# A change to a kernel

A Trainium2 kernel in raw Bass. Each change is traced through the code before it is run; then its result is given, and at the end why.

## The inputs

The reference program's inputs, by name, type and shape:

~~~text
x: float32 [3125, 256]
src: int32 [100000]
dst: int32 [100000]
edge_attr_128: float32 [100000, 128]
edge_weight: float32 [100000]
edge_weight_n2: float32 [100000]
L0_gnn_W1: float32 [256, 256]
L0_gnn_W2: float32 [256, 256]
L1_gnn_Wn: float32 [256, 256]
L1_gnn_bn: float32 [256]
L1_gnn_We: float32 [256, 128]
L1_gnn_be: float32 [256]
L1_gnn_attn: float32 [1, 1, 256]
L2_gnn_gamma: float32 [256]
L2_gnn_beta: float32 [256]
L2_gnn_W_in: float32 [256, 256]
L2_gnn_b_in: float32 [256]
L2_gnn_W_out: float32 [256, 256]
L2_gnn_b_out: float32 [256]
L2_gnn_W_x2i: float32 [512, 512]
L2_gnn_b_x2i: float32 [512]
L2_gnn_W_h2h: float32 [256, 512]
L3_gnn_W_conv: float32 [256, 128]
L3_gnn_b_conv: float32 [128]
L3_gnn_W_lin: float32 [128, 64]
L3_gnn_b_lin: float32 [64]
L3_gnn_W_dec1: float32 [64, 128]
L3_gnn_b_dec1: float32 [128]
L3_gnn_W_dec2: float32 [128, 256]
L3_gnn_b_dec2: float32 [256]
~~~

## The kernel

This version passes the check below. Parts that the changes do not touch are left out, as marked.

~~~python
import concourse.bass as bass
from concourse import mybir
from contextlib import ExitStack
fp32 = mybir.dt.float32
bf16 = mybir.dt.bfloat16
i32 = mybir.dt.int32
ALU = mybir.AluOpType
ACT = mybir.ActivationFunctionType
AX = mybir.AxisListType
ds = bass.ds
N = 3125
E = 100000
D = 256
DE = 128
P = 125
NB = N // P
EC = E // P
L = 128
BUCKETS = NB * NB
G = 8
RING = 4
PARTS = 4
W = G // PARTS
NC = (E + BUCKETS * (L - 1)) // L + (G - 1) * NB
NC = -(-NC // G) * G
NG = NC // G
NT = -(-NG // RING)
NGA = (NT + 1) * RING
NCA = NGA * G
F = 8
SRC, DST, WIN, WOUT, EDGE = range(5)
TS = 128
# ... lines 33 to 35 left out
class Steps:
    def __init__(self, sems, unroll, amount=1, i0=0):
        self.sems, self.unroll, self.amount, self.i0 = sems, unroll, amount, i0
    def from_turn(self, i0):
        return Steps(self.sems, self.unroll, self.amount, i0)
    def sem(self, j):
        return self.sems[j % len(self.sems)]
# ... lines 43 to 45 left out
    def after(self, eng, i, j):
        eng.wait_ge(self.sem(j), (self._count(i, j) + 1) * self.amount)
    def freed(self, eng, i, j):
        eng.wait_ge(self.sem(j), self._count(i, j) * self.amount)
class Chain:
    def __init__(self, eng, sem, start=0):
        self.eng, self.sem, self.start, self.n = eng, sem, start, 0
    def __call__(self, ins):
        self.n += 1
        ins.then_inc(self.sem, 1)
        self.eng.wait_ge(self.sem, self.start + self.n)
class Scope:
    def __init__(self, nc, ctx, tag):
        self.nc, self.ctx, self.tag = nc, ctx, tag
        self.sems = []
        self.regs = {}
    def sb(self, name, shape, dt=fp32):
        return self.ctx.enter_context(self.nc.sbuf_tensor(f"{self.tag}_{name}", shape, dt))
    def ps(self, name, shape, dt=fp32):
        return self.ctx.enter_context(self.nc.psum_tensor(f"{self.tag}_{name}", shape, dt))
    def sem(self, name):
        self.sems.append(self.ctx.enter_context(self.nc.semaphore(f"{self.tag}_{name}")))
        return self.sems[-1]
    def registers(self, eng, name):
        if (eng, name) not in self.regs:
            self.regs[eng, name] = [self.ctx.enter_context(eng.register(f"{self.tag}_{name}{n}")) for n in range(G)]
        return self.regs[eng, name]
# ... lines 73 to 80 left out
def phase_order(nc, k, src, dst, w_in, w_out, edge_attr, we, be, attn):
    ctx = ExitStack()
    with ctx:
# ... lines 84 to 98 left out
        with ExitStack() as inner:
# ... lines 100 to 118 left out
            row = a.sb("row", [1, NCA])
            rq = a.sb("rq", [1, NCA])
            pT = a.ps("pT", [128, 16, 128])
            pM = a.ps("pM", [128, 512])
            pK = a.ps("pK", [128, 512])
            pR = a.ps("pR", [128, 1024])
            loaded, consts, filled = a.sem("loaded"), a.sem("consts"), a.sem("filled")
            dve_chain, keyed, hot, turned = a.sem("dve_chain"), a.sem("keyed"), a.sem("hot"), a.sem("turned")
            copied, stored, counted, summed, m4ed = (a.sem(n) for n in ("copied", "stored", "counted", "summed", "m4ed"))
# ... lines 128 to 130 left out
            with nc.Block() as block:
# ... lines 132 to 152 left out
                def _(pool):
# ... lines 154 to 165 left out
                    nc.gpsimd.memset(k["ident"][:, :], 0.0).then_inc(pool_chain, 1)
# ... lines 167 to 169 left out
                    made(nc.gpsimd.affine_select(out=k["ident"][:, :], in_=k["ident"][:, :], compare_op=ALU.not_equal,
# ... lines 171 to 176 left out
                def _(dve):
# ... lines 178 to 184 left out
                    for raw, blk, f in ((raws, sblk, SRC), (rawd, dblk, DST)):
# ... lines 186 to 191 left out
                    for blk, oh in ((sblk, ohs), (dblk, ohd)):
                        v.tensor_tensor(oh[:, :, :], blk[:, :].unsqueeze(2).to_broadcast([P, EC, NB]),
                                        io25[:, :].unsqueeze(1).to_broadcast([P, EC, NB]), ALU.is_equal).then_inc(hot, 1)
                    dve.wait_ge(counted, 1)
                    v.tensor_copy(m4[:, :], pM[0:4 * NB, 0:4 * NB]).then_inc(m4ed, 1)
                    dve.wait_ge(summed, 1)
                    chain(v.tensor_copy(tot[:, :], pK[0:NB, 0:NB]))
                    chain(v.tensor_scalar(nch[:, :], tot[:, :], (L - 1) / 2.0, 1.0 / L, ALU.add, ALU.mult))
# ... lines 200 to 202 left out
                    chain(v.tensor_scalar(grp[:, :], inc[:, NB - 1:NB], (G - 1) / 2.0, 1.0 / G, ALU.add, ALU.mult))
# ... lines 204 to 208 left out
                    chain(v.tensor_scalar(turns[:, :], pK[0:1, 128 + NB:129 + NB], (RING - 1) / 2.0, 1.0 / RING, ALU.add, ALU.mult))
# ... lines 210 to 213 left out
                    chain(v.scalar_tensor_tensor(first[:, :], g0[:, :].to_broadcast([NB, NB]), float(G), first[:, :], ALU.mult, ALU.add))
                    chain(v.tensor_scalar(base[:, :], first[:, :], float(L), None, ALU.mult))
# ... lines 216 to 221 left out
                    for h in range(4):
                        w = NCA // 4
                        dve.wait_ge(rowed, h + 1)
                        chain(v.tensor_copy(row[:, h * w:(h + 1) * w], pR[0:1, (h % 2) * 512:(h % 2) * 512 + w]))
                        dve.sem_inc(packed, 1)
                    chain(v.tensor_scalar(row[:, :], row[:, :], -1.0, None, ALU.add))
                    chain(v.tensor_scalar(rq[:, :], row[:, :], -float(NB // 2), 1.0 / NB, ALU.add, ALU.mult))
                    chain(v.tensor_scalar(rq[:, :], rq[:, :], MAGIC, None, ALU.add))
                    chain(v.tensor_scalar(rq[:, :], rq[:, :], -MAGIC, None, ALU.add))
                    chain(v.scalar_tensor_tensor(row[:, :], rq[:, :], -float(NB), row[:, :], ALU.mult, ALU.add))
                    chain(v.tensor_scalar(k["tile_at"][:, :], row[:, :], float(TS), None, ALU.mult))
                    chain(v.tensor_scalar(k["parts_at"][SRC][:, :], row[:, :], 3.0, None, ALU.mult))
                    chain(v.tensor_scalar(k["parts_at"][DST][:, :], rq[:, :], 3.0, None, ALU.mult))
                @block.scalar
                def _(act):
# ... lines 237 to 239 left out
                    for t in range(2):
                        act.wait_ge(turned, t + 1)
                        nc.scalar.copy(keyt[:, t, :, :], pT[0:100, 8 * t:8 * t + 8, 0:P]).then_inc(copied, 1)
                @block.tensor
                def _(pe):
                    t_ = nc.tensor
                    pe.wait_ge(spread, 1)
                    for t in range(2):
                        t_.matmul(pK[0:P, 384:512], attnb[:, t, :], we_sb[:, t, :], start=(t == 0), stop=(t == 1))
                    for t in range(2):
                        ins = t_.matmul(pM[0:P, 256:257], attnb[:, t, :], bec[:, t:t + 1], start=(t == 0), stop=(t == 1))
                    ins.then_inc(vdone, 1)
                    pe.wait_ge(keyed, 1)
                    for t, what in enumerate((key, dblk)):
                        for q in range(8):
                            ins = t_.transpose(pT[0:100, 8 * t + q, 0:P], what[:, 100 * q:100 * q + 100], k["ident"][0:P, 0:P])
                        ins.then_inc(turned, 1)
                    pe.wait_ge(hot, 2)
                    t_.matmul(pM[0:4 * NB, 0:4 * NB], k["zeros_bf"][0:P, 0:4 * NB], k["zeros_bf"][0:P, 0:4 * NB],
                              start=True, stop=False, skip_group_check=True)
                    with pe.Fori(0, EC // 8) as i:
                        for j in range(2):
                            c = 8 * i + 4 * j
                            t_.matmul(pM[0:4 * NB, 0:4 * NB], ohd[:, ds(c, 4), :].rearrange("p a b -> p (a b)"),
                                      ohs[:, ds(c, 4), :].rearrange("p a b -> p (a b)"),
                                      start=False, stop=False, skip_group_check=True)
                    t_.matmul(pM[0:4 * NB, 0:4 * NB], k["zeros_bf"][0:P, 0:4 * NB], k["zeros_bf"][0:P, 0:4 * NB],
                              start=False, stop=True, skip_group_check=True).then_inc(counted, 1)
                    pe.wait_ge(m4ed, 1)
                    for j in range(4):
                        ins = t_.matmul(pK[0:NB, 0:NB], k["ident"][0:4 * NB, NB * j:NB * j + NB],
                                        m4[:, NB * j:NB * j + NB], start=(j == 0), stop=(j == 3))
                    ins.then_inc(summed, 1)
                    pe.wait_ge(grouped, 1)
                    t_.matmul(pK[0:1, 128:128 + NB + 1], grp[:, :], ptri[:, 0:NB + 1], start=True, stop=True)
                    t_.matmul(pK[0:NB, 256:257], ptri[:, 0:NB], grp[:, :], start=True, stop=True).then_inc(prefixed, 1)
                    pe.wait_ge(listed, 1)
                    for h in range(4):
# ... lines 278 to 280 left out
                        t_.matmul(pR[0:1, (h % 2) * 512:(h % 2) * 512 + w], k["ones"][0:NB, 0:1],
                                  acc[:, h * w:(h + 1) * w], start=True, stop=True).then_inc(rowed, 1)
            clear_semaphores(nc, a)
        with ExitStack() as inner:
# ... lines 285 to 301 left out
            pK = b.ps("pK", [128, 512])
            pL = b.ps("pL", [128, 2, 512])
            loaded = b.steps("loaded", 2, 2, 16)
            hot = b.steps("hot", 2, 2)
# ... lines 306 to 311 left out
            dve_chain, passed = b.sem("dve_chain"), b.sem("passed")
            slots = k["slots"].rearrange("l c f -> (l c) f")
            PER = 13
            with nc.Block() as block:
                @block.sync
                def _(sp):
# ... lines 318 to 320 left out
                    with sp.Fori(0, EC // C // 2) as i:
                        for h in range(2):
                            ranked.freed(sp, i, h)
                            hot.freed(sp, i, h)
# ... lines 325 to 329 left out
                def _(dve):
# ... lines 331 to 334 left out
                    with dve.Fori(0, EC // C // 2) as i:
                        for h in range(2):
# ... lines 337 to 345 left out
                            dve.sem_inc(hot.sem(h), 1)
# ... lines 347 to 351 left out
                            chain(v.tensor_reduce(col[:, h, :], prod[:, h, :, :], AX.X, ALU.add))
# ... lines 353 to 358 left out
                            chain(v.tensor_reduce(pos[:, h, :], hit[:, h, :, :], AX.X, ALU.add))
                            chain(v.tensor_tensor(pos[:, h, :], pos[:, h, :], rank[:, h, :], ALU.add))
                            chain(v.tensor_scalar(chk[:, h, :], pos[:, h, :], -(L - 1) / 2.0, 1.0 / L, ALU.add, ALU.mult))
                            chain(v.tensor_scalar(chk[:, h, :], chk[:, h, :], MAGIC, None, ALU.add))
                            chain(v.tensor_scalar(chk[:, h, :], chk[:, h, :], -MAGIC, None, ALU.add))
                            chain(v.scalar_tensor_tensor(pos[:, h, :], chk[:, h, :], -float(L), pos[:, h, :], ALU.mult, ALU.add))
# ... lines 365 to 380 left out
                def _(pe):
                    t_ = nc.tensor
                    t_.matmul(pK[0:NB, 0:NB], k["ident"][0:NB, 0:NB], base[:, :], start=True, stop=False,
                              skip_group_check=True).then_inc(counted, 1)
                    with pe.Fori(0, EC // C // 2) as i:
                        for h in range(2):
                            g = 2 * i + h
                            hot.after(pe, i, h)
                            placed.freed(pe, i, h)
                            for j in range(C):
                                pe.wait_ge(copied, g * C + j + 1)
                                t_.matmul(pK[0:NB, 0:NB], ohd[:, h, j, :], ohs[:, h, j, :], start=False, stop=False,
                                          skip_group_check=True).then_inc(counted, 1)
                                ins = t_.matmul(pL[0:P, h, NB * j:NB * j + NB], ohdT[:, h, j * P:(j + 1) * P], pre[:, h, j, :],
# ... lines 395 to 397 left out
                def _(pool):
                    with pool.Fori(0, EC // C // 2) as i:
                        for h in range(2):
                            placed.after(pool, i, h)
                            staged.after(pool, i, h)
                            pool.sem_inc(passed, 1)
# ... lines 404 to 410 left out
class Norm:
    CHAINED = 5
    def __init__(self, s):
        self.stats, self.mv = s.sb("stats", [P, 2, 6]), s.sb("mv", [P, 2, 2])
        self.ve, self.sd, self.rs = s.sb("ve", [P, 2]), s.sb("sd", [P, 2]), s.sb("rs", [P, 2])
        self.shifted = s.steps("shifted")
        self.rooted = s.steps("rooted")
        self.passed = s.sem("passed")
    def on_dve(self, nc, dve, chain, i, j, r, y):
        h, v = j % 2, nc.vector
        chain(v.bn_stats(self.stats[:, h, :], r))
        dve.sem_inc(self.passed, 1)
        chain(v.bn_aggr(self.mv[:, h, :], self.stats[:, h, :]))
        chain(v.tensor_scalar(self.ve[:, h:h + 1], self.mv[:, h, 1:2], EPS, None, ALU.add))
        dve.sem_inc(self.shifted.sem(j), 1)
        self.rooted.after(dve, i, j)
        chain(v.reciprocal(self.rs[:, h:h + 1], self.sd[:, h:h + 1]))
        chain(v.tensor_scalar(y, r, self.mv[:, h, 0:1], self.rs[:, h:h + 1], ALU.subtract, ALU.mult))
    def on_act(self, nc, act, i, j):
        h = j % 2
        self.shifted.after(act, i, j)
        nc.scalar.activation(self.sd[:, h:h + 1], self.ve[:, h:h + 1], ACT.Sqrt).then_inc(self.rooted.sem(j), 1)
def load_rows(sp, rows, sem):
    for tile, vector in rows:
        sp.dma_start(tile[:, :], vector.partition_broadcast(P)).then_inc(sem, 16)
def group_range(eng, k, d):
    g0 = eng.value_load(k["group_start"][0:1, ds(d, 1)], min_val=0, max_val=NG - 1)
    g1 = eng.value_load(k["group_start"][0:1, ds(d + 1, 1)], min_val=1, max_val=NG)
    return g0, g1
def tiles_of(ps):
    return ps[0:P, 0:NB * TS].rearrange("p (s q) -> p s q", q=TS)
def word(k, c, f):
# ... lines 443 to 453 stand in the diff
                         skip_group_check=True)
class Ring:
    def __init__(self, s, parts):
        self.parts = parts
        self.buf = s.sb("ring", [L, RING, len(parts), G * P], bf16)
        self.landed = [s.sem(f"landed{r}") for r in range(RING)]
        self.arrived, self.passed = s.sem("arrived"), s.sem("ring_passed")
    def on_sp(self, sp, k, read):
        hot = k["hot"]
        def load(g, j):
            for n, part in enumerate(self.parts):
                sp.dma_start(self.buf[:, j % RING, n, :], hot[ds(g, 1), :, part, :].rearrange("o p n -> (o p) n")
                             ).then_inc(self.landed[j % RING], 16)
        n = 16 * len(self.parts)
        for j in range(RING - 1):
            load(j, j)
        with sp.Fori(0, turns_of(sp, k)) as i:
            for j in range(RING):
                g = RING * i + j
                for sem in read:
                    sp.wait_ge(sem, g)
                load(g + RING - 1, j + RING - 1)
                sp.wait_ge(self.landed[j], n * i + n)
                sp.sem_inc(self.arrived, 1)
        turns = turns_of(sp, k)
        for j in range(RING - 1):
            sp.wait_ge(self.landed[j], n * turns + n)
        sp.sem_inc(self.passed, 1)
    def part(self, g, n, c0=0, c1=G):
        return self.slot(g % RING, n, c0, c1)
    def slot(self, r, n, c0, c1):
        return self.buf[:, ds(r, 1), n, c0 * P:c1 * P].rearrange("p a n -> p (a n)")
def phase_adjacency(nc, k):
    ctx = ExitStack()
    with ctx:
        s = Scope(nc, ctx, "adj")
# ... lines 490 to 499 stand in the diff
            @block.sync
            def _(sp):
                sp.dma_start(k["edges"][:, :, :], k["slots"]).then_inc(loaded, 16)
                turns = turns_of(sp, k)
                with sp.Fori(0, turns + 1) as i:
                    for j in range(RING):
                        g = RING * i + j
                        sp.wait_ge(hot, g + 1)
                        sp.dma_start(k["hot"][ds(g, 1)].rearrange("o p t n -> (o p) (t n)"),
                                     ring[:, j, :, :].rearrange("p t n -> p (t n)")).then_inc(saved[j], 16)
                turns = turns_of(sp, k)
                for j in range(RING):
                    sp.wait_ge(saved[j], 16 * turns + 16)
# ... lines 513 to 519 stand in the diff
                        g = RING * i + j
                        dve.wait_ge(used, g + 1)
                        dve.wait_ge(saved[j], 16 * i)
                        for c in range(G):
                            for f in (SRC, DST):
                                ins = nc.vector.tensor_scalar(ring[:, j, f, c * P:(c + 1) * P], k["iota_bf"][:, :],
# ... lines 526 to 531 stand in the diff
                dve.wait_ge(ended, 1)
            @block.scalar
            def _(act):
                with act.Fori(0, NB // 5) as i:
                    for j in range(5):
                        d = 5 * i + j
                        g1 = act.value_load(k["group_start"][0:1, ds(d + 1, 1)], min_val=1, max_val=NG)
                        act.wait_ge(used, g1 + RING)
                        act.wait_ge(stored[j % 2], 16 * (i * len(range(j % 2, 5, 2)) + j // 2))
                        nc.scalar.copy(T[:, j % 2, :, :], tiles_of(ps)[:, :, 0:P]).then_inc(moved, 1)
                        act.wait_ge(moved, d + 1)
                        act.dma_start(k["counts"][ds(d, 1)].rearrange("o p n -> (o p) n"),
                                      T[:, j % 2, :, :].rearrange("p s q -> p (s q)")).then_inc(stored[j % 2], 16)
                act.wait_ge(shifted, 1)
                nc.scalar.activation(root[:, :], deg[:, :], ACT.Sqrt).then_inc(rooted, 1)
                act.wait_ge(stored[0], 16 * 15)
                act.wait_ge(stored[1], 16 * 10)
            @block.tensor
# ... lines 550 to 577 stand in the diff
    with ctx:
        s = Scope(nc, ctx, tag)
        ring = Ring(s, (part,))
        v3 = s.sb("v3", [P, NB, 3], bf16)
        rest = s.sb("rest", [P, NB])
        ident_bf = s.sb("ident_bf", [L, L], bf16)
        turned = s.sb("turned", [P, 2, G * L], bf16)
        pt = s.ps("pt", [128, 2, G * L])
        pz = s.ps("pz", [128, 2, 512])
        z = s.sb("z", [L, 2, 2 * G])
        split, chain_sem = s.sem("split"), s.sem("chain")
        flipped, copied = s.sem("flipped"), s.sem("copied")
        looked = s.steps("looked", 2, 2)
        finished = s.steps("finished", 2, 2)
        ended = s.sem("ended")
        with nc.Block() as block:
            @block.sync
            def _(sp):
                ring.on_sp(sp, k, [flipped])
            @block.tensor
            def _(pe):
                t_ = nc.tensor
                def turn(g, j):
                    pe.wait_ge(ring.arrived, g + 1)
                    pe.wait_ge(copied, g + 1)
                    for c in range(G):
                        ins = t_.matmul(pt[0:P, j % 2, L * c:L * c + L], ring.buf[:, j, 0, c * P:(c + 1) * P], ident_bf[:, :],
# ... lines 605 to 621 stand in the diff
                    for j in range(RING):
                        turn(RING * i + j, j)
                        if j > 0:
                            look(i, RING * i + j - 1, j - 1)
                    look(i, RING * i + RING - 1, RING - 1)
            @block.scalar
            def _(act):
                with act.Fori(0, turns_of(act, k)) as i:
                    for j in range(RING):
                        g = RING * i + j
                        act.wait_ge(flipped, g + 1)
                        if j < 2:
                            looked.freed(act, i, 1)
                        else:
                            looked.after(act, i, 0)
                        nc.scalar.copy(turned[:, j % 2, :], pt[0:P, j % 2, :]).then_inc(copied, 1)
            @block.vector
            def _(dve):
                v = nc.vector
                chain = Chain(dve, chain_sem)
                chain(v.tensor_copy(ident_bf[:, :], k["ident"][:, :]))
# ... lines 643 to 651 left out
                with dve.Fori(0, turns_of(dve, k)) as i:
                    for h in range(2):
                        g = RING * i + 2 * h
                        chain = Chain(dve, chain_sem, n + (2 * i + h) * per_turn)
                        looked.after(dve, i, h)
                        chain(v.tensor_reduce(z[:, h, :], pz[0:L, h, 0:6 * G].rearrange("p (c t) -> p c t", t=3), AX.X, ALU.add))
# ... lines 658 to 661 left out
def phase_greatest(nc, k, logit, greatest):
    ctx = ExitStack()
    with ctx:
        s = Scope(nc, ctx, "max")
        ring = Ring(s, (DST,))
        far = s.sb("far", [L, 2, 4 * P], bf16)
        top8 = s.sb("top8", [L, G, P])
        tops = s.sb("tops", [L, NB, P])
        ps = s.ps("ps", [128, 4096])
        read, chain_a, chain_d, topped, turned, passed = (
            s.sem(n) for n in ("read", "chain_a", "chain_d", "topped", "turned", "passed"))
        with nc.Block() as block:
            @block.sync
            def _(sp):
                ring.on_sp(sp, k, [read])
            @block.vector
            def _(dve):
                v = nc.vector
                with dve.Fori(0, NB) as d:
# ... lines 681 to 683 left out
                    dve.sem_inc(passed, 1)
                    with dve.Fori(g0, g1) as g:
                        c1 = Chain(dve, chain_a, g * 3)
                        dve.wait_ge(ring.arrived, g + 1)
                        for h in range(2):
                            ins = v.tensor_scalar(far[:, h, :], ring.part(g, 0, 4 * h, 4 * h + 4), -1.0, BIG, ALU.add, ALU.mult)
                            c1(ins) if h == 1 else None
                        dve.sem_inc(read, 1)
                        for c in range(G):
                            ins = v.scalar_tensor_tensor(top8[:, c, :], far[:, c // 4, (c % 4) * P:(c % 4 + 1) * P],
                                                         logit[:, ds(G * g + c, 1)], top8[:, c, :], ALU.add, ALU.max)
                        c1(ins)
                        c1(v.tensor_copy(far[0:1, 0, 0:1], far[0:1, 0, 0:1]))
                    chain(v.tensor_reduce(tops[:, ds(d, 1), :].rearrange("p a n -> p (a n)"),
                                          top8[:, :, :].rearrange("p j q -> p q j"), AX.X, ALU.max))
                dve.sem_inc(topped, 1)
                dve.sem_inc(read, RING)
                dve.wait_ge(turned, 1)
                v.tensor_reduce(greatest, ps[0:P, 0:NB * L].rearrange("p (b l) -> p b l", l=L), AX.X, ALU.max).then_inc(topped, 1)
                dve.wait_ge(topped, 2)
            @block.tensor
            def _(pe):
                pe.wait_ge(topped, 1)
                for b in range(NB):
                    ins = nc.tensor.transpose(ps[0:P, L * b:L * b + L], tops[:, b, :], k["ident"][:, :])
                ins.then_inc(turned, 1)
        clear_semaphores(nc, s)
def phase_weighted(nc, k, tag, by_dst, table, width, weight, make):
    ctx = ExitStack()
    with ctx:
        s = Scope(nc, ctx, tag)
        ring = Ring(s, (SRC, DST))
        lf, rf = (SRC, DST) if by_dst else (DST, SRC)
        left, right = s.sb("left", [L, PARTS, W, P]), s.sb("right", [L, PARTS, W, P])
        H = s.sb("H", [P, NB, width])
        T = [s.sb(f"T{h}", [P, NB, P]) for h in range(2)]
        ps = s.ps("ps", [128, 4096])
        loaded, moved, last_moved = s.sem("loaded"), s.sem("moved"), s.sem("last_moved")
        left_ready, right_ready, used = (s.steps(n, PARTS, PARTS) for n in ("left", "right", "used"))
        half = 12 if by_dst else 16
        summed, read = (s.sem("summed"), s.sem("read")) if by_dst else (None, None)
        pairs = -(-NB // 2)
        multiplied, added = (None, None) if by_dst else (s.steps("multiplied", 2, pairs), s.steps("added", 2, pairs))
        product = (lambda h, n=width: ps[0:P, 3584 - 512 * (h % 2):3584 - 512 * (h % 2) + n])
        s.read = read
        hooks = make(s)
        def blocks(eng, step):
            for d in range(3):
                step(d, d % 2, min(d, 2))
            with eng.Fori(0, (NB - 3) // 2) as i:
                for j in range(2):
                    step(2 * i + 3 + j, (j + 1) % 2, 2)
        def tiles_full(eng, g1):
            for f in range(PARTS):
                used.freed(eng, g1, f)
        def tiles_free(eng, d, n):
            if n == 2 and by_dst:
                eng.wait_ge(summed, d - 1)
            elif n == 2:
                for h in range(2):
                    multiplied.freed(eng, d - 1, h)
        with nc.Block() as block:
            @block.sync
            def _(sp):
                sp.dma_start(H[:, :, :], table.rearrange("b p n -> p b n")).then_inc(loaded, 16)
                ring.on_sp(sp, k, [left_ready.sem(PARTS - 1), right_ready.sem(PARTS - 1)])
            @block.tensor
            def _(pe):
                t_ = nc.tensor
                def multiply(d, h, after_last):
                    if by_dst:
                        pe.wait_ge(moved, 2 * d + 2)
                        if not isinstance(d, int) or d > 0:
                            pe.wait_ge(read, d)
                        for q in range(NB):
                            ins = t_.matmul(product(0), T[h][:, q, :], H[:, q, :], start=(q == 0), stop=(q == NB - 1))
                        ins.then_inc(summed, 1)
                        return
                    pe.wait_ge(moved, 2 * d + 2)
                    for r in range(pairs):
                        if r == 1:
                            pe.wait_ge(last_moved, after_last)
                        if not isinstance(d, int) or d + r // 2 > 0:
                            added.freed(pe, d, r)
                        for q in range(2 * r, min(2 * r + 2, NB)):
                            ins = t_.matmul(product(r, 2 * D)[:, q % 2 * D:q % 2 * D + D], T[h][:, q, :],
                                            H[:, ds(d, 1), :].rearrange("p a n -> p (a n)"), start=True, stop=True)
                        ins.then_inc(multiplied.sem(r), 1)
                def step(d, h, n):
                    g0, g1 = group_range(pe, k, d)
                    if n > 0:
                        pe.wait_ge(moved, 2 * d)
                    if n == 2 and not by_dst:
# ... lines 777 to 792 stand in the diff
            @block.scalar
            def _(act):
                def widen(g):
                    r = act.snap(g % RING, min_val=0, max_val=RING - 1)
                    act.wait_ge(ring.arrived, g + 1)
                    for f in range(PARTS):
                        used.freed(act, g, f)
                        nc.scalar.copy(left[:, f, :, :].rearrange("p c n -> p (c n)"), ring.slot(r, lf, W * f, W * f + W)
                                       ).then_inc(left_ready.sem(f), 1)
                def take(d):
                    act.wait_ge(summed, d + 1)
                    nc.scalar.copy(hooks["rows"](act, d), product(0)).then_inc(read, 1)
                def step(d, h, n):
                    g0, g1 = group_range(act, k, d)
                    widen(g0)
                    if n == 2 and by_dst:
                        take(d - 2)
                    with act.Fori(g0 + 1, g1) as g:
                        widen(g)
                    tiles_full(act, g1)
                    tiles_free(act, d, n)
                    nc.scalar.copy(T[h][:, 0:half, :], tiles_of(ps)[:, 0:half, 0:P]).then_inc(moved, 1)
# ... lines 815 to 817 left out
                act.drain().then_inc(left_ready.sem(PARTS - 1), RING)
# ... lines 819 to 823 left out
            def _(dve):
# ... lines 825 to 830 left out
                def step(d, h, n):
                    g0, g1 = group_range(dve, k, d)
                    with dve.Fori(g0, g1) as g:
                        r = dve.snap(g % RING, min_val=0, max_val=RING - 1)
                        dve.wait_ge(ring.arrived, g + 1)
                        for f in range(PARTS):
                            used.freed(dve, g, f)
                            v.tensor_tensor(right[:, f, :, :], ring.slot(r, rf, W * f, W * f + W).rearrange("p (c n) -> p c n", n=P),
                                            weight(G * g + W * f, W).unsqueeze(2).to_broadcast([L, W, P]), ALU.mult
# ... lines 840 to 842 left out
                    if by_dst:
                        v.tensor_copy(T[h][:, half:NB, :], tiles_of(ps)[:, half:NB, 0:P]).then_inc(moved, 1)
# ... lines 845 to 847 left out
                    v.tensor_copy(T[h][:, NB - 1, :], tiles_of(ps)[:, NB - 1, 0:P]).then_inc(last_moved, 1)
                    v.tensor_copy(T[h][:, half:NB - 1, :], tiles_of(ps)[:, half:NB - 1, 0:P]).then_inc(moved, 1)
# ... lines 850 to 856 left out
                dve.drain().then_inc(right_ready.sem(PARTS - 1), RING)
# ... lines 858 to 869 left out
def phase_attended(nc, k, x1, x2):
    PER = 9
    def make(s):
        b = {n: s.sb(n, [P, w]) for n, w in (("den", 1), ("stats", 6), ("mv", 2), ("ve", 1), ("sd", 1), ("rs", 1), ("r", D), ("y", D))}
        X = s.sb("X", [P, NB, D])
        sums = s.sb("sums", [P, D + 1])
        xin, varied, rooted, finished, stored, chain_sem, passed = (
            s.sem(n) for n in ("xin", "varied", "rooted", "finished", "stored", "chain", "passed"))
        def pool(pool):
            pool.dma_start(X[:, :, :], x1.rearrange("b p n -> p b n")).then_inc(xin, 16)
# ... lines 880 to 885 left out
        def act(act, d):
            act.wait_ge(varied, d + 1)
            nc.scalar.activation(b["sd"][:, :], b["ve"][:, :], ACT.Sqrt).then_inc(rooted, 1)
        def dve(dve, d):
# ... lines 890 to 896 left out
            chain(v.tensor_tensor(r, r, X[:, ds(d, 1), :].rearrange("p a n -> p (a n)"), ALU.add))
            chain(v.bn_stats(stats, r))
            dve.sem_inc(passed, 1)
# ... lines 900 to 902 left out
            dve.wait_ge(rooted, d + 1)
# ... lines 904 to 911 left out
def phase_gated_in(nc, k, table):
# ... lines 913 to 925 left out
    phase_weighted(nc, k, "gin", True, table, D, lambda c, n: k["edges"][:, ds(c, n), WIN], make)
def phase_gated_out(nc, k, table):
# ... lines 928 to 938 left out
    phase_weighted(nc, k, "gou", False, table, D, lambda c, n: k["edges"][:, ds(c, n), WOUT], make)
def phase_gemm(nc, k, tag, src, kc, weights, width, out, out_width, rows, chained, epilogue, prepare=None):
# ... lines 941 to 944 left out
    with ctx:
# ... lines 946 to 951 left out
        pt = s.ps("pt", [128, 2, 512])
        po = s.ps("po", [128, 2, 512])
        ready, chain_sem, prepared = s.sem("ready"), s.sem("chain"), s.sem("prepared")
        n_ready = 16 * (len(weights) + len(rows))
        with nc.Block() as block:
            @block.sync
            def _(sp):
# ... lines 959 to 961 left out
                with sp.Fori(0, 5) as i:
                    for j in range(5):
                        st["turned"].freed(sp, i + i0, j)
                        sp.dma_start(x[:, j % 2, :], src[ds(5 * i + j, 1)].rearrange("o p n -> (o p) n")).then_inc(st["loaded"].sem(j), 16)
# ... lines 966 to 974 left out
            def _(act):
                with act.Fori(0, 5) as i:
                    for j in range(5):
                        st["turned"].after(act, i + i0, j)
# ... lines 979 to 982 left out
            def _(pe):
                t_ = nc.tensor
                def turn(i, j):
                    st["loaded"].after(pe, i + i0, j)
                    st["copied"].freed(pe, i + i0, j)
                    for t in range(kc):
                        ins = t_.transpose(pt[:, j % 2, 128 * t:128 * t + P], x[:, j % 2, 128 * t:128 * t + 128], k["ident"][0:P, 0:P])
                    ins.then_inc(st["turned"].sem(j), 1)
                def multiply(i, j):
                    st["copied"].after(pe, i + i0, j)
                    st["finished"].freed(pe, i + i0, j)
                    for t in range(kc):
                        ins = t_.matmul(po[0:P, j % 2, 0:width], xt[:, j % 2, t, :], w[:, t, :], start=(t == 0), stop=(t == kc - 1))
# ... lines 996 to 1018 left out
def phase_apply(nc, k, tag, table, width, out, rows, chained, epilogue, resid=None, norm=False):
# ... lines 1020 to 1023 left out
    with ctx:
# ... lines 1025 to 1027 left out
        X = s.sb("X", [P, NB, D]) if resid is not None else None
# ... lines 1029 to 1031 left out
        po = s.ps("po", [128, 2, 512])
# ... lines 1033 to 1035 left out
        with nc.Block() as block:
            @block.sync
            def _(sp):
                sp.dma_start(H[:, :, :], table.rearrange("b p n -> p b n")).then_inc(ready, 16)
                if resid is not None:
                    sp.dma_start(X[:, :, :], resid.rearrange("b p n -> p b n")).then_inc(ready, 16)
                load_rows(sp, [(tiles[name], vec) for name, vec in rows.items()], ready)
                with sp.Fori(0, 5) as i:
                    for j in range(5):
                        st["summed"].freed(sp, i + i0, j)
# ... lines 1046 to 1056 left out
            def _(pe):
                pe.wait_ge(ready, n_ready)
                with pe.Fori(0, 5) as i:
                    for j in range(5):
# ... lines 1061 to 1065 left out
                        ins.then_inc(st["summed"].sem(j), 1)
# ... lines 1067 to 1073 left out
            def _(dve):
                dve.wait_ge(ready, n_ready)
                with dve.Fori(0, 5) as i:
                    for j in range(5):
                        b = 5 * i + j
                        chain = Chain(dve, chain_sem, b * chained)
                        st["summed"].after(dve, i + i0, j)
                        st["stored"].freed(dve, i + i0, j)
                        at = (lambda A: A[:, ds(b, 1), :].rearrange("p a n -> p (a n)"))
                        t = tmp[:, j % 2, :]
                        chain(nc.vector.tensor_tensor(t, po[0:P, j % 2, 0:width], at(H), ALU.add))
                        epilogue(dve, chain, i, j, b, t, y[:, j % 2, :], tiles, at(X) if X is not None else None, nm)
# ... lines 1086 to 1088 left out
def phase_attention(nc, k, x1, x2):
    with ExitStack() as ctx:
        s = Scope(nc, ctx, "soft")
        k["prob"] = logit = s.sb("prob", [L, NCA])
        greatest = s.sb("greatest", [P, NB])
        diff = s.sb("diff", [L, 2, 2 * G])
        v = nc.vector
        def to_logits(dve, chain, z, g):
            c = G * g
            chain(v.tensor_tensor(z, z, k["edges"][:, ds(c, 2 * G), EDGE], ALU.add))
            chain(v.scalar_tensor_tensor(logit[:, ds(c, 2 * G)], z, 0.01, z, ALU.mult, ALU.max))
        def to_differences(dve, chain, z, g):
            chain(v.tensor_tensor(logit[:, ds(G * g, 2 * G)], logit[:, ds(G * g, 2 * G)], z, ALU.subtract))
# ... lines 1102 to 1105 left out
        phase_lookup(nc, k, "lmx", DST, greatest[:, :], 2, to_differences)
# ... lines 1107 to 1114 left out
def phase_batch_norm(nc, k, x2, gamma, beta):
    ctx = ExitStack()
    with ctx:
        s = Scope(nc, ctx, "bn")
        X, Q = s.sb("X", [P, NB, D]), s.sb("Q", [P, NB, D])
        mean, scale, root = s.sb("mean", [P, D]), s.sb("scale", [P, D]), s.sb("root", [P, D])
        gm, bt = s.sb("gm", [P, D]), s.sb("bt", [P, D])
        pm, pv = s.ps("pm", [P, D]), s.ps("pv", [P, D])
        loaded, meaned, centred, squared, varied, shifted, rooted, chain_sem, done, stored = (
            s.sem(n) for n in ("loaded", "meaned", "centred", "squared", "varied", "shifted", "rooted", "chain", "done", "stored"))
        with nc.Block() as block:
            @block.sync
            def _(sp):
                sp.dma_start(X[:, :, :], x2.rearrange("b p n -> p b n")).then_inc(loaded, 16)
# ... lines 1129 to 1133 left out
            def _(pe):
                pe.wait_ge(loaded, 48)
                for q in range(NB):
                    ins = nc.tensor.matmul(pm[:, :], k["ones"][0:P, :], X[:, q, :], start=(q == 0), stop=(q == NB - 1))
# ... lines 1138 to 1143 left out
            def _(act):
                act.wait_ge(centred, 1)
                nc.scalar.activation(Q[:, :, :], X[:, :, :], ACT.Square).then_inc(squared, 1)
                act.wait_ge(shifted, 1)
                nc.scalar.activation(root[:, :], scale[:, :], ACT.Sqrt).then_inc(rooted, 1)
            @block.vector
            def _(dve):
# ... lines 1151 to 1156 left out
                v.tensor_tensor(X[:, :, :], X[:, :, :], wide(mean), ALU.subtract).then_inc(centred, 1)
                dve.wait_ge(varied, 1)
                v.tensor_scalar(scale[:, :], pv[:, :], 1.0 / N, EPS, ALU.mult, ALU.add).then_inc(shifted, 1)
                dve.wait_ge(rooted, 1)
                chain(v.reciprocal(scale[:, :], root[:, :]))
                chain(v.tensor_tensor(scale[:, :], scale[:, :], gm[:, :], ALU.mult))
                chain(v.tensor_tensor(Q[:, :, :], X[:, :, :], wide(scale), ALU.mult))
                v.tensor_tensor(Q[:, :, :], Q[:, :, :], wide(bt), ALU.add).then_inc(done, 1)
        clear_semaphores(nc, s)
def phase_gates(nc, k, x2, w_x2i, b_x2i, w_h2h, x3):
    ctx = ExitStack()
    KC = 3 * D // 128
    with ctx:
# ... lines 1170 to 1173 left out
        X, Hn = s.sb("X", [P, NB, D]), s.sb("Hn", [P, NB, D])
# ... lines 1175 to 1177 left out
        pt, po = s.ps("pt", [128, 2, 1024]), s.ps("po", [128, 2, 512])
# ... lines 1179 to 1182 left out
        loaded, turned, copied, multiplied, finished, stored = (
            k["gemm_steps"][n].from_turn(i0) for n in ("loaded", "turned", "copied", "multiplied", "finished", "stored"))
        biased, gated = s.steps("biased"), s.steps("gated")
        PER = 5 + Norm.CHAINED
        with nc.Block() as block:
            @block.sync
            def _(sp):
# ... lines 1190 to 1192 left out
                sp.dma_start(X[:, :, :], x2.rearrange("b p n -> p b n")).then_inc(ready, 16)
                sp.dma_start(Hn[:, :, :], k["cat"][:, :, 2 * D:3 * D].rearrange("b p n -> p b n")).then_inc(ready, 16)
                with sp.Fori(0, 5) as i:
                    for j in range(5):
                        turned.freed(sp, i, j)
# ... lines 1198 to 1207 left out
            def _(pe):
                t_ = nc.tensor
                def turn(i, j):
                    loaded.after(pe, i, j)
                    copied.freed(pe, i, j)
                    for t in range(KC):
                        ins = t_.transpose(pt[:, j % 2, 128 * t:128 * t + P], x[:, j % 2, 128 * t:128 * t + 128], k["ident"][0:P, 0:P])
                    ins.then_inc(turned.sem(j), 1)
                pe.wait_ge(ready, 80)
                with pe.Fori(0, 5) as i:
                    turn(i, 0)
                    for j in range(5):
# ... lines 1220 to 1223 left out
                        for t in range(KC):
                            ins = t_.matmul(po[0:P, j % 2, :], xt[:, j % 2, t, :], w[:, t, :], start=(t == 0), stop=(t == KC - 1))
# ... lines 1226 to 1244 left out
            def _(dve):
                v = nc.vector
                dve.wait_ge(ready, 80)
                with dve.Fori(0, 5) as i:
                    for j in range(5):
                        b, h = 5 * i + j, j % 2
                        chain = Chain(dve, chain_sem, b * PER)
                        at = (lambda A: A[:, ds(b, 1), :].rearrange("p a n -> p (a n)"))
# ... lines 1253 to 1267 left out
def phase_decoder(nc, k, h3, w_lin, b_lin, w_dec1, b_dec1, w_dec2, b_dec2, x3, out):
    ctx = ExitStack()
    HID0, HID1 = w_lin.shape
    with ctx:
# ... lines 1272 to 1276 left out
        X = s.sb("X", [P, NB, D])
        r, y = s.sb("r", [P, 2, D]), s.sb("y", [P, 2, D])
        pt, pz, pd, po = (s.ps(n, [128, 2, 512]) for n in ("pt", "pz", "pd", "po"))
# ... lines 1280 to 1283 left out
        loaded, turned, copied, multiplied, finished, stored = (
# ... lines 1285 to 1287 left out
        with nc.Block() as block:
            @block.sync
            def _(sp):
# ... lines 1291 to 1296 left out
                sp.dma_start(X[:, :, :], x3.rearrange("b p n -> p b n")).then_inc(ready, 16)
# ... lines 1298 to 1310 left out
            def _(pe):
                t_ = nc.tensor
                def turn(i, j):
                    loaded.after(pe, i, j)
                    copied.freed(pe, i, j)
                    t_.transpose(pt[:, j % 2, 0:P], x[:, j % 2, :], k["ident"][0:P, 0:P]).then_inc(turned.sem(j), 1)
                pe.wait_ge(ready, 16 * 7)
                with pe.Fori(0, 5) as i:
                    turn(i, 0)
                    for j in range(5):
# ... lines 1321 to 1325 left out
                        t_.matmul(pz[0:HID1, h, 0:P], wl[:, :], ht[:, h, :], start=True, stop=True).then_inc(lined.sem(j), 1)
                        z_ready.after(pe, i, j)
                        d_ready.freed(pe, i, j)
                        t_.matmul(pd[0:HID0, h, 0:P], w1[:, :], zt[:, h, :], start=True, stop=True).then_inc(decoded.sem(j), 1)
                        d_ready.after(pe, i, j)
                        finished.freed(pe, i, j)
                        t_.matmul(po[0:P, h, 0:D], dt[:, h, :], w2[:, :], start=True, stop=True).then_inc(multiplied.sem(j), 1)
            @block.scalar
            def _(act):
                act.wait_ge(ready, 16 * 7)
                with act.Fori(0, 5) as i:
                    for j in range(5):
# ... lines 1338 to 1343 left out
                        nc.scalar.activation(zt[:, h, :], pz[0:HID1, h, 0:P], ACT.Identity, bias=bl[:, :]).then_inc(z_ready.sem(j), 1)
# ... lines 1345 to 1364 left out
def build_program(nc, a, out):
    ctx = ExitStack()
    with ctx:
        s = Scope(nc, ctx, "all")
        def dram(name, shape):
            return nc.dram_tensor(name, shape, fp32).ap()
        k = {
            "iota": s.sb("iota", [128, P]), "iota_bf": s.sb("iota_bf", [128, P], bf16),
            "ones": s.sb("ones", [128, P]), "zeros_bf": s.sb("zeros_bf", [128, 512], bf16),
            "ident": s.sb("ident", [128, 128]),
            "group_start": s.sb("group_start", [1, 32], i32), "tile_at": s.sb("tile_at", [1, NCA], i32),
            "parts_at": [s.sb(f"parts_at{f}", [1, NCA], i32) for f in (SRC, DST)],
            "dinv": s.sb("dinv", [P, NB]), "hs": s.sb("hs", [P, NB]),
            "hot": nc.dram_tensor("hot", [NGA, L, 2, G * P], bf16).ap(), "slots": dram("slots", [L, NCA, F]), "key_rows": dram("key_rows", [EC, P]), "dblk_rows": dram("dblk_rows", [EC, P]),
# ... lines 1379 to 1460 left out
~~~

## The check

Each version is built for the chip and then run in the instruction-level simulator with its race detector on. The run must end, and the outputs must be finite and agree with the reference within bounds. A version can fail by a data race, a semaphore race, a deadlock, NaN or inf, wrong values, a read of memory that it has not written, or a refusal by the build. The simulator fills memory that was never written with NaN and refuses most reads of bytes that still belong to an earlier tile.

## Change 1, to the kernel above

~~~diff
--- before.py
+++ after.py
@@ -443,11 +443,14 @@
     return k["edges"][:, ds(c, 1), f:f + 1].rearrange("p a b -> p (a b)")
 def turns_of(eng, k):
     return eng.value_load(k["group_start"][0:1, 30:31], min_val=1, max_val=NT)
-def load_offsets(eng, s, name, table, c, most):
-    regs = s.registers(eng, name)
-    for q in range(0, G, 4):
-        eng.load(regs[q:q + 4], table[0:1, ds(c + q, 4)])
-    return [eng.snap(r, min_val=0, max_val=most) for r in regs]
+class Offsets:
+    def __init__(self, eng, s, name, table, most):
+        self.eng, self.table, self.most = eng, table, most
+        self.regs = s.registers(eng, name)
+    def load(self, c, h):
+        self.eng.load(self.regs[4 * h:4 * h + 4], self.table[0:1, ds(c + 4 * h, 4)])
+    def four(self, h):
+        return [self.eng.snap(r, min_val=0, max_val=self.most) for r in self.regs[4 * h:4 * h + 4]]
 def zero_tiles(nc, k, ps):
     for q in range(7):
         nc.tensor.matmul(ps[:, 512 * q:512 * q + 512], k["zeros_bf"][:, 0:128], k["zeros_bf"][:, :], start=True, stop=False,
@@ -490,10 +493,11 @@
         T = s.sb("T", [P, 2, NB, P])
         ring = s.sb("ring", [L, RING, 2, G * P], bf16)
         deg, root = s.sb("deg", [P, NB]), s.sb("root", [P, NB])
-        ones_bf = s.sb("ones_bf", [L, 1], bf16)
+        row_bf = s.sb("row_bf", [L, NB * (NB + 1)], bf16)
+        row = s.sb("row", [NB, P])
         ps = s.ps("ps", [128, 4096])
-        started, loaded, hot, used, moved, summed, ended, rooted, shifted, passed = (
-            s.sem(n) for n in ("started", "loaded", "hot", "used", "moved", "summed", "ended", "rooted", "shifted", "passed"))
+        started, turned, loaded, hot, used, moved, summed, ended, rooted, shifted, passed = (
+            s.sem(n) for n in ("started", "turned", "loaded", "hot", "used", "moved", "summed", "ended", "rooted", "shifted", "passed"))
         saved = [s.sem(f"saved{r}") for r in range(RING)]
         stored = [s.sem(f"stored{r}") for r in range(2)]
         with nc.Block() as block:
@@ -513,7 +517,9 @@
                 sp.sem_inc(passed, 1)
             @block.vector
             def _(dve):
-                nc.vector.memset(ones_bf[:, :], 1.0).then_inc(started, 1)
+                nc.vector.memset(row_bf[:, :], 0.0).then_inc(started, 1)
+                dve.wait_ge(started, 1)
+                nc.vector.memset(row_bf[:, :].rearrange("p (d n) -> p d n", n=NB + 1)[:, :, 0:1], 1.0).then_inc(started, 1)
                 dve.wait_ge(loaded, 16)
                 with dve.Fori(0, turns_of(dve, k) + 1) as i:
                     for j in range(RING):
@@ -526,6 +532,9 @@
                                                               word(k, G * g + c, f), None, ALU.is_equal)
                         ins.then_inc(hot, 1)
                 dve.wait_ge(summed, 1)
+                nc.vector.tensor_reduce(row[:, :], ps[0:NB, 3584:3584 + G // 2 * P].rearrange("p (c n) -> p n c", n=P),
+                                        AX.X, ALU.add).then_inc(turned, 1)
+                dve.wait_ge(summed, 2)
                 nc.vector.tensor_scalar(deg[:, :], ps[0:P, 3584:3584 + NB], 1.0, None, ALU.add).then_inc(shifted, 1)
                 dve.wait_ge(rooted, 1)
                 nc.vector.reciprocal(k["dinv"][:, :], root[:, :]).then_inc(ended, 1)
@@ -550,28 +559,39 @@
             def _(pe):
                 t_ = nc.tensor
                 pe.sem_inc(used, RING)
-                pe.wait_ge(started, 1)
+                pe.wait_ge(started, 2)
                 t_.matmul(ps[0:P, 3584:4096], k["zeros_bf"][:, 0:P], k["zeros_bf"][:, :], start=True, stop=False,
                           skip_group_check=True)
+                at = Offsets(pe, s, "at", k["tile_at"], (NB - 1) * TS)
+                for h in range(2):
+                    at.load(0, h)
                 with pe.Fori(0, NB // 5) as i:
                     for j in range(5):
                         d = 5 * i + j
                         g0, g1 = group_range(pe, k, d)
                         zero_tiles(nc, k, ps)
                         with pe.Fori(g0, g1) as g:
-                            at = load_offsets(pe, s, "at", k["tile_at"], G * g, (NB - 1) * TS)
                             pe.wait_ge(hot, g + 1)
                             for c in range(G):
+                                if c % 4 == 0:
+                                    four = at.four(c // 4)
                                 left, right = (ring[:, ds(g % RING, 1), f, c * P:(c + 1) * P].rearrange("p a n -> p (a n)")
                                                for f in (SRC, DST))
-                                t_.matmul(ps[0:P, ds(at[c], P)], left, right, start=False, stop=False,
+                                t_.matmul(ps[0:P, ds(four[c % 4], P)], left, right, start=False, stop=False,
                                           skip_group_check=True)
-                                ins = t_.matmul(ps[0:P, ds(d + 3584, 1)], right, ones_bf[:, :], start=False, stop=False,
-                                                skip_group_check=True)
+                                if c % 4 == 3:
+                                    at.load(G * (g + 1), c // 4)
+                            for h in range(2):
+                                ins = t_.matmul(ps[0:NB, 3584:3584 + G // 2 * P], row_bf[:, ds(d * NB, NB)],
+                                                ring[:, ds(g % RING, 1), DST, h * G // 2 * P:(h + 1) * G // 2 * P
+                                                     ].rearrange("p a n -> p (a n)"),
+                                                start=False, stop=False, skip_group_check=True)
                             ins.then_inc(used, 1)
                         pe.wait_ge(moved, d + 1)
                 pe.drain().then_inc(summed, 1)
                 pe.drain().then_inc(used, 2 * RING)
+                pe.wait_ge(turned, 1)
+                t_.transpose(ps[0:P, 3584:3584 + NB], row[:, :], k["ident"][0:NB, 0:NB]).then_inc(summed, 1)
         clear_semaphores(nc, s)
 def phase_lookup(nc, k, tag, part, values, per_turn, finish, prepare=None):
     ctx = ExitStack()
@@ -605,17 +625,23 @@
                                         start=True, stop=True)
                     ins.then_inc(flipped, 1)
                 def look(i, g, j):
-                    at = load_offsets(pe, s, "at", k["parts_at"][part], G * g, (NB - 1) * 3)
                     pe.wait_ge(copied, g + 3)
                     if j % 2 == 0:
                         finished.freed(pe, i, j // 2)
                     v3f = v3[:, :, :].rearrange("p b n -> p (b n)")
                     for c in range(G):
                         o = (j % 2) * 3 * G + 3 * c
-                        ins = t_.matmul(pz[0:L, j // 2, o:o + 3], turned[:, j % 2, L * c:L * c + L], v3f[:, ds(at[c], 3)],
+                        if c % 4 == 0:
+                            four = at.four(c // 4)
+                        ins = t_.matmul(pz[0:L, j // 2, o:o + 3], turned[:, j % 2, L * c:L * c + L], v3f[:, ds(four[c % 4], 3)],
                                         start=True, stop=True)
+                        if c % 4 == 3:
+                            at.load(G * (g + 1), c // 4)
                     if j % 2 == 1:
                         ins.then_inc(looked.sem(j // 2), 1)
+                at = Offsets(pe, s, "at", k["parts_at"][part], (NB - 1) * 3)
+                for h in range(2):
+                    at.load(0, h)
                 pe.wait_ge(split, 1)
                 pe.sem_inc(copied, 2)
                 with pe.Fori(0, turns_of(pe, k)) as i:
@@ -777,16 +803,22 @@
                         added.freed(pe, d - 1, 1)
                     zero_tiles(nc, k, ps)
                     with pe.Fori(g0, g1) as g:
-                        at = load_offsets(pe, s, "at", k["tile_at"], G * g, (NB - 1) * TS)
                         for f in range(PARTS):
+                            if W * f % 4 == 0:
+                                four = at.four(W * f // 4)
                             left_ready.after(pe, g, f)
                             right_ready.after(pe, g, f)
                             for c in range(W):
-                                ins = t_.matmul(ps[0:P, ds(at[W * f + c], P)], left[:, f, c, :], right[:, f, c, :],
+                                ins = t_.matmul(ps[0:P, ds(four[(W * f + c) % 4], P)], left[:, f, c, :], right[:, f, c, :],
                                                 start=False, stop=False, skip_group_check=True)
                             ins.then_inc(used.sem(f), 1)
+                            if W * (f + 1) % 4 == 0:
+                                at.load(G * (g + 1), W * f // 4)
                     if n > 0:
                         multiply(d - 1, 1 - h, d + 1)
+                at = Offsets(pe, s, "at", k["tile_at"], (NB - 1) * TS)
+                for h in range(2):
+                    at.load(0, h)
                 pe.wait_ge(loaded, 16)
                 blocks(pe, step)
                 multiply(NB - 1, (NB - 1) % 2, NB)
~~~

### Trace

1. The hunks, in order.
   - `load_offsets` becomes class `Offsets`: 8 registers per scope, `load(c, h)` fills registers 4h..4h+3 from `table[c+4h : c+4h+4]`, and `four(h)` snaps those four.
   - Adjacency allocations: `ones_bf` goes, `row_bf` [128, 650] bf16 and `row` [25, 125] fp32 come, and so does semaphore `turned`.
   - DVE start: two memsets of `row_bf`, each raising `started`.
   - DVE end: a `tensor_reduce` of PSUM bank 7 into `row`, inc `turned`, then a wait `summed` 2.
   - PE adjacency: wait `started` 2, prefetched offsets, two degree matmuls per group instead of eight, and a final transpose into bank 7.
   - Lookup and weighted: prefetched offsets in `look` and `step`.

2. Constants. NC = (100000 + 625*127)//128 + 7*25 = 1401 + 175 = 1576, NG = 197, NT = 50, NGA = 204, NCA = 1632.

3. Offsets in adjacency. Before the loops, `at.load(0, 0)` and `at.load(0, 1)` read entries 0..3 and 4..7. In group g = 0, c = 0 snaps half 0, c = 0..3 use `four[0..3]`, and c = 3 loads entries 8..11. Then c = 4 snaps half 1, and c = 7 loads 12..15. Group 1 therefore finds 8..15. Across blocks, `group_range` takes entry d+1 as the end of d and as the start of d+1, so g runs without a gap. The count starts at 0 if the first entry is 0. Its final store is not printed, but ring consumption already relies on that (`hot` at g+1). The last group, 196, loads 1576..1583, inside 1632. Those values are never snapped, so no bound on their value applies.

4. Could a load overwrite a register whose matmul has not read it? The load stands after the four matmuls that use the half, on the same instruction stream. Each use goes through `eng.snap`, taken before the load and renewed by `four` after it. Even if snap were only a name for the register, the matmuls precede the load in the sequencer that resolves addresses. No stale value arises in either reading.

5. Offsets in lookup. `look` is called for g = 4i, 4i+1, 4i+2, 4i+3, strictly rising (three calls with `j > 0`, then the last). Each ends with both halves of g+1 loaded. Largest g is 4*49+3 = 199, so the load reaches 1600..1607, inside 1632.
   Might a builder bound count i = 50? Then it would reach 1639. The ring code reads `hot[ds(g + RING - 1, 1)]` in a loop of the same length. With i = 50 that would be 206 against 204 rows and would already be refused. The inclusive reading is excluded by a kernel that builds. `at` is assigned before the first `look` runs, so the closure resolves.

6. Offsets in weighted. W = 2. f = 0: 0 % 4 == 0, snap half 0, uses indices 0, 1. f = 1: indices 2, 3, then 4 % 4 == 0 loads half 1*2//4 = 0. f = 2: snap half 4//4 = 1, indices 0, 1. f = 3: indices 2, 3, then 8 % 4 == 0 loads half 6//4 = 1. Every half is reloaded after its last use. Steps 0, 1, 2 and then the `Fori` share the same registers, and `multiply` does not touch them. The initial loads come before `pe.wait_ge(loaded, 16)`, but `loaded` guards H, not `tile_at`. `tile_at` is written in the order phase's block.

7. `row_bf`. The view with n = 26 gives 25 rows of 26, and the ones land at columns 26d. The stationary window is columns 25d..25d+24. Column 26d = 25d + d lies in it at position d. The neighbour 26(d-1) falls in the window only if d >= 26, and 26(d+1) only if d+2 <= 24-d*0-24, which never holds. Correction to that last form: 26d+26 <= 25d+24 needs d <= -2, also never. At d = 0 the one is at position 0; at d = 12 column 312 in window 300..324, position 12; at d = 24 column 624 in 600..624, position 24. So only output row d receives sums, and the other rows get +0.

8. Order of the memsets. The first raises `started` to 1, `dve.wait_ge(started, 1)` follows, and the second raises it to 2. Only the first can meet the wait for 1, because the second is issued after it. PE waits for 2. All 650 columns are written before PE reads.

9. Degree matmuls. Output `ps[0:25, 3584:4084]` is 500 fp32 in bank 7 (3584..4095). The moving slice `h * G // 2 * P` gives 0..500 and 500..1000 of the 1000-wide ring row. Both halves accumulate into the same 500 columns, giving c and c+4 together, which is wanted for a sum. The stationary operand is [128, 25] and the moving [128, 500], both bf16. The opening zero matmul with `start=True` over `ps[0:P, 3584:4096]` sets the written bits in all four quadrants. `zero_tiles` restarts banks 0..6 only, and the Trainium skill on PSUM limits such a clear to the one bank and the quadrants written. Bank 7's sums survive all 25 blocks.

10. Ring release. `ins.then_inc(used, 1)` now sits on the second degree matmul, last of the group. The Trainium skill on TensorE says MATMULs complete in program order, so tile and degree reads of the slot are over by then. ACT's `used` wait of g1+4 keeps its count: 4 initial plus one per group.

11. Ending. PE: drain raises `summed` to 1, drain raises `used` by 8, and only then comes wait `turned` 1. Does DVE leave its loop? It needs used >= 4*turns+4 <= ng+7, while `used` reaches ng+12 before PE blocks. DVE then passes `summed` 1, reduces and raises `turned`. PE transposes and raises `summed` to 2, and DVE computes `deg`. There is no cycle here. `summed` 2 can come only from the transpose, and `turned` has one inc. It is made with `s.sem`, hence in the scope's clear list.

12. Reduce. The view `p (c n) -> p n c` with n = 125 is [25, 125, 4], and X adds the four chunk classes into `row` [25, 125]. Every column read was written. VectorE may read PSUM, and it writes SBUF. Counts stay far under 2^24, so fp32 is exact.

13. Transpose. `row` [25, 125] with identity [25, 25] gives [125, 25] at 3584..3608, and `deg` reads exactly that, node by block as before. It follows the form of the order phase's transpose (in [P, 100], identity P, out [100, P]). It overwrites columns DVE has read, ordered by `turned`. Is the still unstopped group in bank 7 an obstacle? That group was opened with `skip_group_check=True`, and the old code had DVE read it unstopped. Lookup's plain `start=True` matmuls also land on physical banks that adjacency left unstopped. Nothing on the page shows that the builder objects within one tensor. DVE and PE never touch bank 7 together, since each handover has a semaphore.

14. Space and names. `row_bf` is 1300 bytes and `row` 500 per partition, beside T at 25000 and the ring at 16000, so growth is small. No printed line still uses `ones_bf` or `load_offsets`.

15. Weighing. Prefetch indices, window arithmetic and the end handshake all close. The riskiest new access is the transpose into bank 7, closed by `pe.wait_ge(turned, 1)` before it and `dve.wait_ge(summed, 2)` after it. The forecast is that the version passes, with a small remainder for a builder check on the transpose or on register use.

Verdict before the run: it passes the check (chance of passing: 88 in 100).

### Result

The version passed the check.

## Why change 1 passed

A near version deadlocked:

~~~text
DeadlockException: Deadlock detected!
simulate(): machine quiescent with 8 timeline(s) still parked — deadlock:
  Core 0: PE waits for DVE, DVE waits for PE.
  The program has branches, so an instruction said to be still to come may never run.
  Core 0: PE is stuck at I-2929 (Matmult, kernel.py:593): adj_turned (Sem160) is 0 and must be >= 1. DVE I-1646 (TensorReduce, kernel.py:535) would add 1, but comes 69 instructions after I-1380, where DVE is stuck.
  Core 0: DVE is stuck at I-1380 (EventSemaphore, just before kernel.py:531): adj_used (Sem163) is 150 and must be >= 151. PE I-2930 (Drain, just after kernel.py:593) would add 8, but comes 1 instruction after I-2929, where PE is stuck.
[cut]
~~~

From that version to this one:

~~~diff
--- before.py
+++ after.py
@@ -590,7 +590,7 @@
                         pe.wait_ge(moved, d + 1)
                 pe.drain().then_inc(summed, 1)
+                pe.drain().then_inc(used, 2 * RING)
                 pe.wait_ge(turned, 1)
                 t_.transpose(ps[0:P, 3584:3584 + NB], row[:, :], k["ident"][0:NB, 0:NB]).then_inc(summed, 1)
-                pe.drain().then_inc(used, 2 * RING)
         clear_semaphores(nc, s)
 def phase_lookup(nc, k, tag, part, values, per_turn, finish, prepare=None):
~~~

The riskiest place is the new exchange at the end of adjacency. PE now waits for DVE on `turned`, while DVE still builds padding groups that PE never consumes.

The DVE loop runs `turns_of(dve, k) + 1` trips, each group behind `dve.wait_ge(used, g + 1)`. PE starts `used` at RING and adds one per real group. In the near version it stopped at 150, so 146 groups were consumed. That gives 37 turns and a last DVE wait for 152. DVE stopped at g = 150, needing 151. Its `tensor_reduce`, the only increment of `turned`, came later, while PE already stood at the transpose behind `pe.wait_ge(turned, 1)`. The missing 8 came from the drain just after it.

The only difference here is that `pe.drain().then_inc(used, 2 * RING)` precedes the wait. It lifts `used` to 158, so DVE finishes its loop, finds `summed` at 1, reduces, and releases PE. `summed` 2 then comes only from the transpose. The deciding rule comes from the code and is confirmed by the message: an increment that a peer needs before it can make its own increment must not stand behind the wait for that increment of the peer.

The rest holds too: each offset half is reloaded after its last use, and column 26d falls at position d of the window from 25d.

On a chip. No chip run of this version is shown, and a pass in the simulator leaves that open.

The trace in hindsight. The forecast was right. Step 11 decided it: the last DVE wait is at most ng+7 and the drain gives ng+12 before PE waits. With 146 groups this is 152 against 158. Step 7 writes one garbled bound, for the neighbour 26(d+1), and restates it in place as d <= -2.

Step 13 left open whether the builder objects to a transpose into a bank whose group was never stopped; the pass settles that for this checker only. The pass likewise supports the register reuse of step 4. Step 3 rested on an unprinted final store of `group_start`, and step 11's claim that `turned` is cleared rests on the body of `clear_semaphores`, which is left out.

To carry over. When a change adds a wait for a peer near the end of a phase, compare the peer's highest remaining wait, padding trips included, with what has been released before that new wait.
